# An extra load on the sync queue at the end of the gate projection, from the DRAM spill tensor `ud` into the low-part buffer `xl`

A Trainium2 kernel in raw Bass, reviewed for correctness before it was run.

## The reference

~~~python
import numpy as np
import jax
import jax.numpy as jnp
def _softmax(x, axis=-1):
    return jax.nn.softmax(x, axis=axis)
def _gelu(x):
    return jax.nn.gelu(x, approximate=True)
def _silu(x):
    return jax.nn.silu(x)
def _sigmoid(x):
    return jax.nn.sigmoid(x)
def _layernorm(x, axis=-1, eps=1e-05):
    m = jnp.mean(x, axis=axis, keepdims=True)
    v = jnp.var(x, axis=axis, keepdims=True)
    return (x - m) / jnp.sqrt(v + eps)
def _scatter_add(tgt, idx, src, axis=0):
    return tgt.at[idx].add(src)
def _segment_sum(src, seg, n):
    return jax.ops.segment_sum(src, seg, n)
kernel_name = 'mk_decoder_postln_d1_seqx_r4_d2bd4b'
def setup_inputs(seed: int=0):
    np.random.seed(seed)
    _w = jnp.asarray
    def _rec_inputs():
        import jax
        import jax.numpy as jnp
        _rk = jax.random.key(seed)
        x = 7.22e-05 + 1 * jax.random.normal(jax.random.fold_in(_rk, 1), (4, 1024, 256), jnp.float32)
        _lenS = 1024 - jax.random.randint(jax.random.fold_in(_rk, 7), (4,), 0, max(1, 1024 // 4) + 1, jnp.int32)
        _lenS2 = 154 - jax.random.randint(jax.random.fold_in(_rk, 8), (4,), 0, max(1, 154 // 4) + 1, jnp.int32)
        _ctx_1024P = jax.random.normal(jax.random.fold_in(_rk, 11), (4, 16, 256), jnp.float32)
        _ctx_1024c = jax.random.dirichlet(jax.random.fold_in(_rk, 511), 0.3 * jnp.ones((16,), jnp.float32), (4, 154))
        _ctx_1024t = jnp.einsum('bsk,bkd->bsd', _ctx_1024c, _ctx_1024P)
        _ctx_1024t = _ctx_1024t * jax.lax.rsqrt(jnp.mean(jnp.square(_ctx_1024t)) + 1e-12) * 0.953939
        ctx_1024 = 4.13588e-05 + 0.999923 * (_ctx_1024t + 0.3 * jax.random.normal(jax.random.fold_in(_rk, 611), (4, 154, 256), jnp.float32))
        return (x, ctx_1024)
    x, ctx_1024 = _rec_inputs()
    def _L0_attn_setup():
        import jax, jax.numpy as jnp
        import numpy as np
        HIDDEN = 256
        NUM_HEADS = 16
        HEAD = HIDDEN // NUM_HEADS
        LEFT = 64
        RIGHT = 8
        NUM_POS = LEFT + RIGHT + 1
        key = jax.random.key(seed)
        ks = jax.random.split(key, 10)
        s = 1.0 / np.sqrt(HIDDEN)
        return {'hidden_states': jax.random.normal(ks[0], (4, 512, HIDDEN), jnp.float32), 'Wq': jax.random.normal(ks[1], (HIDDEN, HIDDEN), jnp.float32) * s, 'bq': jax.random.normal(ks[2], (HIDDEN,), jnp.float32) * 0.01, 'Wk': jax.random.normal(ks[3], (HIDDEN, HIDDEN), jnp.float32) * s, 'bk': jax.random.normal(ks[4], (HIDDEN,), jnp.float32) * 0.01, 'Wv': jax.random.normal(ks[5], (HIDDEN, HIDDEN), jnp.float32) * s, 'bv': jax.random.normal(ks[6], (HIDDEN,), jnp.float32) * 0.01, 'Wo': jax.random.normal(ks[7], (HIDDEN, HIDDEN), jnp.float32) * s, 'bo': jax.random.normal(ks[8], (HIDDEN,), jnp.float32) * 0.01, 'dist_emb': jax.random.normal(ks[9], (NUM_POS, HEAD), jnp.float32)}
    _L0_attn_all = _L0_attn_setup()
    _L0_attn_in = {k: v for k, v in _L0_attn_all.items() if k in ('Wq', 'bq', 'Wk', 'bk', 'Wv', 'bv', 'Wo', 'bo', 'dist_emb')}
    del _L0_attn_all
    def _L0_xattn_setup():
        import jax, jax.numpy as jnp
        import numpy as np
        B, SQ, SK, D = (4, 512, 512, 256)
        key = jax.random.key(seed)
        ks = jax.random.split(key, 8)
        s = 1.0 / np.sqrt(D)
        return {'input_seq': jax.random.normal(ks[0], (B, SQ, D), jnp.float32), 'condition_seq': jax.random.normal(ks[1], (B, SK, D), jnp.float32), 'Wq': jax.random.normal(ks[2], (D, D), jnp.float32) * s, 'bq': jnp.zeros((D,), jnp.float32), 'Wk': jax.random.normal(ks[3], (D, D), jnp.float32) * s, 'bk': jnp.zeros((D,), jnp.float32), 'Wv': jax.random.normal(ks[4], (D, D), jnp.float32) * s, 'bv': jnp.zeros((D,), jnp.float32)}
    _L0_xattn_all = _L0_xattn_setup()
    _L0_xattn_in = {k: v for k, v in _L0_xattn_all.items() if k in ('Wq', 'bq', 'Wk', 'bk', 'Wv', 'bv')}
    del _L0_xattn_all
    def _L0_ffn_setup():
        import jax, jax.numpy as jnp
        import numpy as np
        BLOCK = 32
        W_BITS = 4
        ACT_BITS = 16
        def act_qdq(x):
            qmax = 2.0 ** (ACT_BITS - 1) - 1.0
            scale = jnp.maximum(jnp.max(jnp.abs(x)) / qmax, 1e-12)
            return jnp.clip(jnp.round(x / scale), -qmax - 1.0, qmax) * scale
        def fixed_qdq_u16(x):
            scale = 1.0 / 65536.0
            return jnp.clip(jnp.round(x / scale), 0.0, 65535.0) * scale
        def lpbq_dequant(w):
            O, I = w.shape
            qmax = 2.0 ** (W_BITS - 1) - 1.0
            wb = w.reshape(O, I // BLOCK, BLOCK)
            s = jnp.maximum(jnp.max(jnp.abs(wb), axis=-1, keepdims=True) / qmax, 1e-12)
            wq = jnp.clip(jnp.round(wb / s), -qmax - 1.0, qmax) * s
            return wq.reshape(O, I)
        key = jax.random.key(seed)
        k1, k2, k3, k4 = jax.random.split(key, 4)
        B, S, H, I = (2, 1024, 256, 768)
        x = jax.random.normal(k1, (B, S, H), jnp.float32)
        w_gate = jax.random.normal(k2, (I, H), jnp.float32) * 0.02
        w_up = jax.random.normal(k3, (I, H), jnp.float32) * 0.02
        w_down = jax.random.normal(k4, (H, I), jnp.float32) * 0.02
        return {'x': x, 'w_gate': w_gate, 'w_up': w_up, 'w_down': w_down}
    _L0_ffn_all = _L0_ffn_setup()
    _L0_ffn_in = {k: v for k, v in _L0_ffn_all.items() if k in ('w_gate', 'w_up', 'w_down')}
    del _L0_ffn_all
    return {'x': x, 'ctx_1024': ctx_1024, 'L0_attn_Wq': _L0_attn_in['Wq'], 'L0_attn_bq': _L0_attn_in['bq'], 'L0_attn_Wk': _L0_attn_in['Wk'], 'L0_attn_bk': _L0_attn_in['bk'], 'L0_attn_Wv': _L0_attn_in['Wv'], 'L0_attn_bv': _L0_attn_in['bv'], 'L0_attn_Wo': _L0_attn_in['Wo'], 'L0_attn_bo': _L0_attn_in['bo'], 'L0_attn_dist_emb': _L0_attn_in['dist_emb'], 'L0_xattn_Wq': _L0_xattn_in['Wq'], 'L0_xattn_bq': _L0_xattn_in['bq'], 'L0_xattn_Wk': _L0_xattn_in['Wk'], 'L0_xattn_bk': _L0_xattn_in['bk'], 'L0_xattn_Wv': _L0_xattn_in['Wv'], 'L0_xattn_bv': _L0_xattn_in['bv'], 'L0_ffn_w_gate': _L0_ffn_in['w_gate'], 'L0_ffn_w_up': _L0_ffn_in['w_up'], 'L0_ffn_w_down': _L0_ffn_in['w_down']}
def reference(x, ctx_1024, L0_attn_Wq, L0_attn_bq, L0_attn_Wk, L0_attn_bk, L0_attn_Wv, L0_attn_bv, L0_attn_Wo, L0_attn_bo, L0_attn_dist_emb, L0_xattn_Wq, L0_xattn_bq, L0_xattn_Wk, L0_xattn_bk, L0_xattn_Wv, L0_xattn_bv, L0_ffn_w_gate, L0_ffn_w_up, L0_ffn_w_down):
    import jax
    import jax.numpy as jnp
    def _L0_attn_ref(hidden_states, Wq, bq, Wk, bk, Wv, bv, Wo, bo, dist_emb):
        import jax, jax.numpy as jnp
        import numpy as np
        HIDDEN = 256
        NUM_HEADS = 16
        HEAD = HIDDEN // NUM_HEADS
        LEFT = 64
        RIGHT = 8
        NUM_POS = LEFT + RIGHT + 1
        B, L, H = hidden_states.shape
        scale = 1.0 / np.sqrt(HEAD)
        def proj(W, b):
            return (hidden_states @ W.T + b).reshape(B, L, NUM_HEADS, HEAD).transpose(0, 2, 1, 3)
        q = proj(Wq, bq)
        k = proj(Wk, bk)
        v = proj(Wv, bv)
        attn = jnp.einsum('bhld,bhrd->bhlr', q, k) * scale
        dist = jnp.arange(L)[None, :] - jnp.arange(L)[:, None]
        dist = jnp.clip(dist, -LEFT, RIGHT) + LEFT
        pos_emb = dist_emb[dist]
        rel = jnp.einsum('bhld,lrd->bhlr', q, pos_emb) * scale
        attn = jax.nn.softmax(attn + rel, axis=-1)
        out = jnp.einsum('bhlr,bhrd->bhld', attn, v)
        out = out.transpose(0, 2, 1, 3).reshape(B, L, H)
        return out @ Wo.T + bo
    def _L0_xattn_ref(input_seq, condition_seq, Wq, bq, Wk, bk, Wv, bv):
        import jax, jax.numpy as jnp
        import numpy as np
        B, SQ, SK, D = (4, 512, 512, 256)
        q = jnp.einsum('bsd,ed->bse', input_seq, Wq) + bq
        k = jnp.einsum('btd,ed->bte', condition_seq, Wk) + bk
        v = jnp.einsum('btd,ed->bte', condition_seq, Wv) + bv
        scores = jnp.einsum('bse,bte->bst', q, k)
        attn = jax.nn.softmax(scores, axis=-1)
        attended = jnp.einsum('bst,bte->bse', attn, v)
        return attended
    def _L0_ffn_ref(x, w_gate, w_up, w_down):
        import jax, jax.numpy as jnp
        import numpy as np
        BLOCK = 32
        W_BITS = 4
        ACT_BITS = 16
        def act_qdq(x):
            qmax = 2.0 ** (ACT_BITS - 1) - 1.0
            scale = jnp.maximum(jnp.max(jnp.abs(x)) / qmax, 1e-12)
            return jnp.clip(jnp.round(x / scale), -qmax - 1.0, qmax) * scale
        def fixed_qdq_u16(x):
            scale = 1.0 / 65536.0
            return jnp.clip(jnp.round(x / scale), 0.0, 65535.0) * scale
        def lpbq_dequant(w):
            O, I = w.shape
            qmax = 2.0 ** (W_BITS - 1) - 1.0
            wb = w.reshape(O, I // BLOCK, BLOCK)
            s = jnp.maximum(jnp.max(jnp.abs(wb), axis=-1, keepdims=True) / qmax, 1e-12)
            wq = jnp.clip(jnp.round(wb / s), -qmax - 1.0, qmax) * s
            return wq.reshape(O, I)
        x = act_qdq(x)
        up = act_qdq(x @ lpbq_dequant(w_up).T)
        gate = act_qdq(x @ lpbq_dequant(w_gate).T)
        sig = fixed_qdq_u16(jax.nn.sigmoid(gate))
        gate = act_qdq(gate * sig)
        o = act_qdq(gate * up)
        return o @ lpbq_dequant(w_down).T
    x = _layernorm(x + _L0_attn_ref(x, L0_attn_Wq, L0_attn_bq, L0_attn_Wk, L0_attn_bk, L0_attn_Wv, L0_attn_bv, L0_attn_Wo, L0_attn_bo, L0_attn_dist_emb), axis=-1)
    x = _layernorm(x + _L0_xattn_ref(x, ctx_1024, L0_xattn_Wq, L0_xattn_bq, L0_xattn_Wk, L0_xattn_bk, L0_xattn_Wv, L0_xattn_bv), axis=-1)
    x = _layernorm(x + _L0_ffn_ref(x, L0_ffn_w_gate, L0_ffn_w_up, L0_ffn_w_down), axis=-1)
    return x
_drawn_inputs = setup_inputs
def setup_inputs(seed=0):
    import zlib
    import numpy as np
    out = dict(_drawn_inputs(seed))
    spreads = {'L0_xattn_bq': (0.0, 0.1), 'L0_xattn_bk': (0.0, 0.8), 'L0_xattn_bv': (0.0, 0.1)}
    factors = {'L0_attn_bq': 8.0, 'L0_attn_bk': 8.0, 'L0_attn_bo': 2.683}
    for name, (base, spread) in spreads.items():
        noise = np.random.default_rng([zlib.crc32(name.encode()), seed]).standard_normal(out[name].shape)
        drawn = base * np.exp(spread * noise) if base else spread * noise
        out[name] = jnp.asarray(drawn.astype(out[name].dtype))
    for name, factor in factors.items():
        out[name] = (out[name] * factor).astype(out[name].dtype)
    return out
~~~

## The kernel before

This version passed the check below.

Parts that the change does not touch are left out, as marked.

~~~python
import concourse.bass as bass
from concourse import mybir
from contextlib import ExitStack
F32 = mybir.dt.float32
F32R = mybir.dt.float32r
BF16 = mybir.dt.bfloat16
ALU = mybir.AluOpType
ACT = mybir.ActivationFunctionType
AX = mybir.AxisListType
P = 128
B, L, D = 4, 1024, 256
N = B * L
NH, HD = 16, 16
LEFT, RIGHT = 64, 8
NJ = LEFT + RIGHT
G = 4
NIT = B * NH // G
HALF = 512
TL = L // P
PADL = P
TW = PADL + NJ + P
WIN = LEFT + P + RIGHT
ZL = LEFT
STEPS = 32
KR = 6 * HD
NP_BUF = 4
LC = 154
FI = 768
FT = FI // P
NBLK = N // HALF
NSC = 5
EPS = 1e-5
QMAX = 32767.0
U16 = 65536.0
TINY = 1e-12
MAGIC = 1.5 * 2.0 ** 23
RMAX = bass.bass_isa.ReduceOp.max
NR = 4
def self_attention(nc, sem, ad, xT, wqT, wkT, wvT, bq, bk, bv, emb, part_of_row, e_lo, e_hi, ident):
    NT = 2 * NIT
    QS = 3
    NW = 3
    NPR = 3
    NB = 3
    LEAD = 8
    CH = 16
    WRAP = RIGHT
    LP = 184
    NC = LP + NJ
    TWID = NC + P
    WID = 2 * P
    VW = HD + 1
    NEG = -3.0e38
    BLKS = 2 * B
    ROW_AT = {0: 0, 1: 1, 3: 2, 4: 3}
    OUT_AT, SHIFT_AT = 2, 5
    ctx = ExitStack()
    with ctx:
        def sb(name, shape, dt=F32):
            return ctx.enter_context(nc.sbuf_tensor(name, shape, dt))
        def dram(name, shape, dt=F32):
            return nc.dram_tensor(name, shape, dt, kind="Internal").ap()
# ... lines 63 to 66 left out
        psT = ctx.enter_context(nc.psum_tensor("scoresT", [P, NB, HALF], F32))
        psO = ctx.enter_context(nc.psum_tensor("attn_out", [P, HALF], F32))
        psX = ctx.enter_context(nc.psum_tensor("scores_for_max", [P, 2, L], F32))
        idf = sb("idf", [P, P])
        nidb = sb("minus_ident", [P, P], BF16)
        embr = sb("embr", [KR, NJ + 1])
# ... lines 73 to 133 left out
        with ExitStack() as early:
            def sbe(name, shape, dt=F32):
                return early.enter_context(nc.sbuf_tensor(name, shape, dt))
# ... lines 137 to 151 left out
        NCONST = 5 + 6
        A_OUT = (14, 9)
        order = [("row", T, j) for T in range(3) for j in range(4)] + [("shift", 0, 0)]
        FIRST = len(order)
# ... lines 156 to 191 left out
        def _(sp):
# ... lines 193 to 197 left out
            for dst, src in ((wq, wqT.rearrange("(c p) n -> p c n", p=P)),
                             (wk, wkT.rearrange("(c p) n -> p c n", p=P)),
                             (wv, wvT.rearrange("(c p) n -> p c n", p=P))):
                sp.dma_start(dst[:], src).then_inc(s_w, 16)
            for dst, src in ((idf[:], ident), (embr[:], emb), (colb[:, 0:2], bq), (colb[:, 2:4], bk), (bvt[:], bv)):
                sp.dma_start(dst, src).then_inc(s_const, 16)
            for slot, p in enumerate((0, 1, 0, 1, 0, 2)):
# ... lines 205 to 482 left out
        def _(dve):
# ... lines 484 to 505 left out
            link(nc.vector.scalar_tensor_tensor(embS[:], embp[:, 2, :], prow[:, 2:3], embt[:, 0, :], ALU.mult, ALU.add))
            nc.vector.tensor_scalar(nidb[:], idf[:], -1.0, None, ALU.mult).then_inc(s_prep, 1)
            dve.wait_ge(s_ones, 1)
            def remainder(k, n):
# ... lines 510 to 577 left out
        def _(pe):
# ... lines 579 to 619 left out
            def turn_out(T):
                pe.wait_ge(o_copied, T + 1)
                bank = bank_for("out", T, 0)
                for q in range(4):
                    last = nc.tensor.transpose(bank[:, q * P:(q + 1) * P], ot[:, q * P:(q + 1) * P], idf[:])
                last.then_inc(t_full, 1)
            def max_chunk(T, c):
# ... lines 627 to 636 left out
            def scores(T, kt, h):
# ... lines 638 to 659 left out
                for n, (q4, before) in enumerate(near):
                    side = w[:, q4, 0:P] if before else w[:, q4, P:WID]
                    last = mm(bank[:, q4 * P:(q4 + 1) * P], side, idf[:], is_transpose=True, start=False,
                              stop=n == len(near) - 1, skip_group_check=True)
                last.then_inc(t_full, 1)
# ... lines 665 to 709 left out
def decoder_rest(nc, sem, ad, x, ident, woT, bo, ctxT, xwq, xwkT, xwvT, xbq, xbk, xbv, w_up, w_gate, w_down, out):
    h2d = nc.dram_tensor("second_norm", [NBLK, HALF, D], F32, kind="Internal").ap()
    ud = nc.dram_tensor("up_raw", [NBLK, P, FT * HALF], F32, kind="Internal").ap()
    s_held = sem("f_held")
    def hold(eng, s, value):
        eng.wait_ge(s, value)
        eng.sem_inc(s_held, 1)
    def tokens(t, n):
        return t[bass.ds(n, 1)].rearrange("a (q p) d -> p (a q) d", p=P)
    with ExitStack() as ctx:
        def sb(name, shape, dt=F32):
            return ctx.enter_context(nc.sbuf_tensor(name, shape, dt))
        idf = sb("ident_f", [P, P])
        wuT = sb("w_upT", [P, 2, FI])
        wgT = sb("w_gateT", [P, 2, FI])
        wdT = sb("w_downT", [P, FT, D])
        neg_half = sb("neg_half", [P, 1])
        amax = sb("amax", [P, NSC, NBLK])
        top = sb("top", [P, NSC])
        top_all = sb("top_all", [P, NSC])
        step = sb("step", [P, NSC])
        inv = sb("inv", [P, NSC])
        stats = sb("stats", [P, 4, 4, 6])
        mv = sb("mean_var", [P, 4, 4, 2])
        rstd = sb("rstd", [P, 4, 4])
        shift = sb("shift", [P, 4, 4])
        magic = sb("magic", [P, 2])
        coarse = sb("coarse", [P, 1])
        ps = ctx.enter_context(nc.psum_tensor("banks", [P, 8, HALF], F32))
        l_sum = sem("l_sum")
        l_stat = sem("l_stat")
        l_aggr = sem("l_aggr")
        l_eps = sem("l_eps")
        l_rstd = sem("l_rstd")
        s_half = sem("s_half")
        t_top = sem("t_top")
        t_all = sem("t_all")
        t_step = sem("t_step")
        t_coarse = sem("t_coarse")
        t_inv = sem("t_inv")
        def norm_stats(dve, i, hf, h):
            hold(dve, l_sum, i + 1)
            for q in range(4):
                last = nc.vector.bn_stats(stats[:, hf, q, :], h[:, q, :])
            last.then_inc(l_stat, 1)
            hold(dve, l_stat, i + 1)
            for q in range(4):
                last = nc.vector.bn_aggr(mv[:, hf, q, :], stats[:, hf, q, :])
            last.then_inc(l_aggr, 1)
        def norm_rstd(pool, i, hf):
            hold(pool, l_aggr, i + 1)
            nc.gpsimd.tensor_scalar(rstd[:, hf, :], mv[:, hf, :, 1], EPS, None, ALU.add).then_inc(l_eps, 1)
            nc.gpsimd.tensor_scalar(shift[:, hf, :], mv[:, hf, :, 0], -1.0, None, ALU.mult).then_inc(l_eps, 1)
            hold(pool, l_eps, 3 * i + 2)
            nc.gpsimd.tensor_tensor(rstd[:, hf, :], rstd[:, hf, :], neg_half[:].to_broadcast([P, 4]), ALU.pow).then_inc(l_eps, 1)
            hold(pool, l_eps, 3 * i + 3)
            nc.gpsimd.tensor_tensor(shift[:, hf, :], shift[:, hf, :], rstd[:, hf, :], ALU.mult).then_inc(l_rstd, 1)
        def norm_scalar(act, i, hf, h, to):
            hold(act, l_rstd, i + 1)
            for q in range(4):
                last = nc.scalar.activation(to[:, q, :], h[:, q, :], ACT.Identity, bias=shift[:, hf, q:q + 1],
                                            scale=rstd[:, hf, q:q + 1])
            return last
        def norm_apply(dve, i, hf, h, to):
            hold(dve, l_rstd, i + 1)
            for q in range(4):
                last = nc.vector.tensor_scalar(to[:, q, :], h[:, q, :], mv[:, hf, q, 0:1], rstd[:, hf, q:q + 1],
                                               ALU.subtract, ALU.mult)
            return last
        def largest_of(dve, k):
            nc.vector.tensor_reduce(top[:, k:k + 1], amax[:, k, :], AX.X, ALU.max).then_inc(t_top, 1)
        def scale_of(dve, k, unit=1.0, coarse=None):
            dve.wait_ge(t_all, k + 1)
            largest = top_all[:, k:k + 1]
            if coarse is not None:
                nc.vector.tensor_tensor(largest, largest, coarse, ALU.mult).then_inc(t_coarse, 1)
                dve.wait_ge(t_coarse, 2)
            nc.vector.tensor_scalar(step[:, k:k + 1], largest, 1.0 / QMAX, TINY * unit, ALU.mult, ALU.max).then_inc(t_step, 1)
            dve.wait_ge(t_step, k + 1)
            nc.vector.reciprocal(inv[:, k:k + 1], step[:, k:k + 1]).then_inc(t_inv, 1)
            if coarse is not None:
                dve.wait_ge(t_inv, k + 1)
                nc.vector.tensor_tensor(inv[:, k:k + 1], inv[:, k:k + 1], coarse, ALU.mult).then_inc(t_inv, 1)
        def scale_pool(pool, k):
            pool.wait_ge(t_top, k + 1)
            nc.gpsimd.partition_all_reduce(top_all[:, k:k + 1], top[:, k:k + 1], P, RMAX).then_inc(t_all, 1)
        cross_attention(nc, sem, hold, tokens, ad, x, ident, woT, bo, ctxT, xwq, xwkT, xwvT, xbq, xbk, xbv,
                        w_up, w_gate, w_down, h2d, idf, wuT, wgT, wdT, neg_half, magic, s_half, amax, ps,
                        l_sum, norm_stats, norm_rstd, norm_scalar)
        with ExitStack() as feed:
            raw = feed.enter_context(nc.sbuf_tensor("raw", [P, NBLK, FT * HALF], F32))
            ub = feed.enter_context(nc.sbuf_tensor("ub", [P, 2, FT * HALF], F32))
            with ExitStack() as first:
                xqT = first.enter_context(nc.sbuf_tensor("xqT", [P, 2, NBLK, HALF], F32))
                project_gate(nc, sem, hold, tokens, h2d, idf, wgT, magic, step, inv, t_inv, ps, xqT, raw, amax, largest_of, scale_of, scale_pool)
                project_up(nc, sem, hold, wuT, ud, magic, step, inv, t_inv, ps, xqT, raw, ub, amax, largest_of, scale_of, scale_pool)
            down(nc, sem, hold, tokens, h2d, ud, wdT, magic, coarse, t_coarse, step, inv, t_inv, ps, raw, ub, amax,
                 largest_of, scale_of, scale_pool, l_sum, norm_stats, norm_rstd, norm_apply, out)
def cross_attention(nc, sem, hold, tokens, ad, x, ident, woT, bo, ctxT, xwq, xwkT, xwvT, xbq, xbk, xbv,
                    w_up, w_gate, w_down, h2d, idf, wuT, wgT, wdT, neg_half, magic, s_half, amax, ps,
                    l_sum, norm_stats, norm_rstd, norm_scalar):
    with ExitStack() as ctx:
        def sb(name, shape, dt=F32):
            return ctx.enter_context(nc.sbuf_tensor(name, shape, dt))
        wo = sb("wo", [P, 2, D])
        xq_w = sb("xq_w", [P, 2, D])
        xk_w = sb("xk_w", [P, 2, D])
        xv_w = sb("xv_w", [P, 2, D])
        bot = sb("bot", [P, D])
        bvt = sb("xbvt", [P, D])
        bqk = sb("bqk", [P, 4])
        cT = sb("cT", [P, 2, B, LC])
        kx = sb("kx", [P, 2, B, LC])
        kq = sb("kq", [P, 2, B, LC])
        kb = sb("kb", [1, B, LC])
        ones = sb("ones", [1, P])
        vx = sb("vx", [P, 2, B, D])
        at = sb("at", [P, 2, 4, D])
        xt = sb("xt", [P, 2, 4, D])
        atT = sb("atT", [P, 2, 2, HALF])
        h = sb("h", [P, 2, 4, D])
        h1 = sb("h1", [P, 2, 4, D])
        h1T = sb("h1T", [P, 2, 2, HALF])
        hr = sb("hr", [P, 2, 4, D])
        nm = sb("nm", [P, 2, 4])
        e = sb("e", [P, 2, 4, LC])
        esum = sb("esum", [P, 2, 4])
        erec = sb("erec", [P, 2, 4])
        eT = sb("eT", [P, 2, 2, HALF])
        g = sb("g", [P, 2, 4, D])
        h2 = sb("h2", [P, 2, 4, D])
        wn = [sb(f"wn{j}", [P, FT * D]) for j in range(3)]
        ws = [sb(f"ws{j}", [P, FT * D // 32]) for j in range(3)]
        wi = [sb(f"wi{j}", [P, FT * D // 32]) for j in range(3)]
        c_key = sem("c_key")
        c_in = sem("c_in")
        ld = [sem(f"d_ld{j}") for j in range(2)]
        d_st = [sem(f"d_st{j}") for j in range(2)]
        d_t1 = sem("d_t1")
        d_atT = sem("d_atT")
        d_y = sem("d_y")
        d_bo = sem("d_bo")
        d_h1 = sem("d_h1")
        d_t2 = sem("d_t2")
        d_h1T = sem("d_h1T")
        d_hr = sem("d_hr")
        c_q = sem("c_q")
        c_m = sem("c_m")
        d_s = sem("d_s")
        d_nm = sem("d_nm")
        d_e = sem("d_e")
        d_t3 = sem("d_t3")
        d_eT = sem("d_eT")
        d_a = sem("d_a")
        d_rec = sem("d_rec")
        d_h2 = sem("d_h2")
        d_am = sem("d_am")
        c_kv = sem("c_kv")
        c_k = sem("c_k")
        c_v = sem("c_v")
# ... lines 870 to 879 left out
        NC_IN = 6
        TAIL = LC - P
# ... lines 882 to 892 left out
        def _(sp):
# ... lines 894 to 900 left out
            sp.dma_start(bot[:], bo).then_inc(c_in, 16)
            sp.dma_start(idf[:], ident).then_inc(c_in, 16)
            def load(b, before=True):
                for hf in range(2):
# ... lines 905 to 908 left out
                    for gr in range(4):
                        sp.dma_start(at[:, hf, :, gr * G * HD:(gr + 1) * G * HD],
                                     ad[bass.ds(4 * b + gr, 1), hf * HALF:(hf + 1) * HALF, :].rearrange(
                                         "a (q p) d -> p (a q) d", p=P)).then_inc(ld[hf], 16)
                    sp.dma_start(xt[:, hf], tokens(x, n)).then_inc(ld[hf], 16)
            def store(b):
                for hf in range(2):
                    hold(sp, d_h2, 2 * b + hf + 1)
                    sp.dma_start(tokens(h2d, 2 * b + hf), h2[:, hf]).then_inc(d_st[hf], 16)
            load(0, False)
            for j, w in enumerate((w_up, w_gate)):
# ... lines 920 to 930 left out
        def _(pool):
            nc.gpsimd.memset(magic[:, 0:1], MAGIC)
            nc.gpsimd.memset(magic[:, 1:2], -MAGIC)
            nc.gpsimd.memset(ones[:], 1.0)
            nc.gpsimd.memset(neg_half[:], -0.5).then_inc(s_half, 1)
# ... lines 936 to 951 left out
        def _(act):
# ... lines 953 to 1006 left out
            run_steps(act, step_of)
            for j, to in enumerate((wuT, wgT, wdT)):
                w = to[:].rearrange("p a b -> p (a b)")
                for k in range(3):
# ... lines 1011 to 1014 left out
        def _(dve):
# ... lines 1016 to 1038 left out
            def largest(b):
                for hf in range(2):
                    n = 2 * b + hf
                    hold(dve, d_h2, n + 1)
                    nc.vector.tensor_reduce(amax[:, 0, bass.ds(n, 1)], h2[:, hf].rearrange("p q d -> p (q d)"), AX.X, ALU.max,
                                            apply_absolute_value=True).then_inc(d_am, 1)
            def sum_front(b, hf):
# ... lines 1046 to 1086 left out
        def _(pe):
# ... lines 1088 to 1117 left out
            def turn_front(b, hf):
                hold(pe, ld[hf], 16 * 5 * (b + 1))
                for c in range(2):
                    for q in range(4):
                        last = tr(ps[:, 2 * hf + c, q * P:(q + 1) * P], at[:, hf, q, c * P:(c + 1) * P], idf[:])
                last.then_inc(d_t1, 1)
            def project_out(b, hf, before=True):
# ... lines 1125 to 1132 left out
            def step_of(b, before, more):
                for hf in range(2):
                    hold(pe, d_h1, 2 * b + hf + 1)
                    for c in range(2):
                        for q in range(4):
                            last = tr(ps[:, 2 * hf + c, q * P:(q + 1) * P], h1[:, hf, q, c * P:(c + 1) * P], idf[:])
                    last.then_inc(d_t2, 1)
                for hf in range(2):
# ... lines 1141 to 1143 left out
                    for q in range(4):
                        o = (q % 2) * D
                        to = ps[:, 4 + 2 * hf + q // 2, o:o + LC]
                        for c in range(2):
                            mm(to, h1T[:, hf, c, q * P:(q + 1) * P], kq[:, c, bass.ds(b, 1), :].rearrange("p a t -> p (a t)"),
                               start=(c == 0), stop=False)
                        last = mm(to, ones[:], kb[:, bass.ds(b, 1), :].rearrange("p a t -> p (a t)"), start=False, stop=True)
                    last.then_inc(d_s, 1)
                if more:
                    for hf in range(2):
                        turn_front(b + 1, hf)
                    for hf in range(2):
                        project_out(b + 1, hf)
                for hf in range(2):
                    hold(pe, d_e, 2 * b + hf + 1)
                    for q in range(4):
                        tr(ps[:, 2 * hf, q * P:(q + 1) * P], e[:, hf, q, 0:P], idf[:])
                        last = tr(ps[0:TAIL, 2 * hf + 1, q * P:(q + 1) * P], e[:, hf, q, P:LC], idf[:])
                    last.then_inc(d_t3, 1)
                for hf in range(2):
                    hold(pe, d_eT, 2 * b + hf + 1)
                    if more:
                        hold(pe, l_sum, front_norm(b + 1, hf) + 1)
                    for q in range(4):
                        to = ps[:, 4 + 2 * hf + q // 2, (q % 2) * D:(q % 2 + 1) * D]
                        mm(to, eT[:, hf, 0, q * P:(q + 1) * P], vx[:, 0, bass.ds(b, 1), :].rearrange("p a d -> p (a d)"),
                           start=True, stop=False)
                        last = mm(to, eT[0:TAIL, hf, 1, q * P:(q + 1) * P],
                                  vx[0:TAIL, 1, bass.ds(b, 1), :].rearrange("p a d -> p (a d)"), start=False, stop=True)
                    last.then_inc(d_a, 1)
            for hf in range(2):
                turn_front(0, hf)
            for hf in range(2):
                project_out(0, hf, False)
            run_steps(pe, step_of)
            for j in range(3):
                pe.wait_ge(w_deq, j + 1)
                for k in range(3):
                    bank = 3 * j + k
                    if bank >= 4:
                        pe.wait_ge(w_copy, bank - 3)
                    for u in range(4):
                        v = 4 * k + u
                        if j < 2:
                            c, t = v // FT, v % FT
                            src = wn[j][:, t * D + c * P:t * D + (c + 1) * P]
                        else:
                            t, c = v // 2, v % 2
                            src = wn[j][:, c * FI + t * P:c * FI + (t + 1) * P]
                        last = tr(ps[:, bank % 4, u * P:(u + 1) * P], src, idf[:])
                    last.then_inc(w_turn, 1)
def run_pairs(eng, body):
    body(0, 0, False)
    body(1, 1, False)
    with eng.Fori(1, NBLK // 2) as j:
        body(2 * j, 0, True)
        body(2 * j + 1, 1, True)
def run_kept_first(eng, body):
    body(0, NBLK - 2, 0, True)
    body(1, NBLK - 1, 1, True)
    with eng.Fori(0, NBLK // 2 - 1) as j:
        for par in range(2):
            body(2 * j + 2 + par, 2 * j + par, par)
def flat(t, n):
    return t[:, bass.ds(n, 1), :].rearrange("p a n -> p (a n)")
def project_gate(nc, sem, hold, tokens, h2d, idf, wgT, magic, step, inv, t_inv, ps, xqT, raw, amax, largest_of, scale_of, scale_pool):
    with ExitStack() as ctx:
        hb = ctx.enter_context(nc.sbuf_tensor("hb", [P, 2, 4, D], F32))
        wgh = ctx.enter_context(nc.sbuf_tensor("w_gate_high", [P, 2, FI], F32R))
        wgl = ctx.enter_context(nc.sbuf_tensor("w_gate_low", [P, 2, FI], F32R))
        xh = ctx.enter_context(nc.sbuf_tensor("x_high", [P, 2, 2, HALF], F32R))
        xl = ctx.enter_context(nc.sbuf_tensor("x_low", [P, 2, 2, HALF], F32R))
        f_ld = [sem(f"f_ld{j}") for j in range(2)]
        f_x = sem("f_x")
        f_xq = sem("f_xq")
        f_t = sem("f_t")
        f_xqT = sem("f_xqT")
        f_xl = sem("f_xl")
        f_wh = sem("f_wh")
        f_wl = sem("f_wl")
        f_g = sem("f_g")
        f_gc = sem("f_gc")
        f_ga = sem("f_ga")
        block = ctx.enter_context(nc.Block())
        @block.sync
        def _(sp):
            def load(n, par, before):
                if before:
                    hold(sp, f_t, n - 1)
                sp.dma_start(hb[:, par], tokens(h2d, n)).then_inc(f_ld[par], 16)
            run_pairs(sp, load)
        @block.gpsimd
        def _(pool):
            scale_pool(pool, 0)
            scale_pool(pool, 1)
        @block.scalar
        def _(act):
            nc.scalar.activation(wgh[:], wgT[:], ACT.Copy).then_inc(f_wh, 1)
            act.wait_ge(t_inv, 1)
            def quantise(n, par):
                hold(act, f_ld[par], 16 * (n // 2 + 1))
                nc.scalar.activation(hb[:, par], hb[:, par], ACT.Identity, bias=magic[:, 0:1], scale=inv[:, 0:1]).then_inc(f_x, 1)
            def copy(n, par):
                hold(act, f_t, n + 1)
                nc.scalar.activation(xh[:, par], ps[:, 6:8, :], ACT.Copy)
                nc.scalar.activation(xqT[:, :, bass.ds(n, 1), :].rearrange("p c a n -> p c (a n)"),
                                     ps[:, 6:8, :], ACT.Copy).then_inc(f_xqT, 1)
            def copy_gate(n):
                for m in range(FT):
                    hold(act, f_g, FT * n + m + 1)
                    nc.scalar.activation(raw[:, bass.ds(n, 1), m * HALF:(m + 1) * HALF].rearrange("p a n -> p (a n)"),
                                         ps[:, m, :], ACT.Copy).then_inc(f_gc, 1)
            quantise(0, 0)
            copy(0, 0)
            quantise(1, 1)
            copy(1, 1)
            with act.Fori(0, NBLK // 2 - 1) as j:
                for par in range(2):
                    quantise(2 * j + 2 + par, par)
                    copy_gate(2 * j + par)
                    copy(2 * j + 2 + par, par)
            copy_gate(NBLK - 2)
            copy_gate(NBLK - 1)
        @block.vector
        def _(dve):
            largest_of(dve, 0)
            scale_of(dve, 0)
            dve.wait_ge(f_wh, 1)
            nc.vector.tensor_tensor(wgl[:], wgT[:], wgh[:].bitcast(F32), ALU.subtract).then_inc(f_wl, 1)
            def quantise(n, par):
                hold(dve, f_x, n + 1)
                nc.vector.tensor_scalar(hb[:, par], hb[:, par], MAGIC, step[:, 0:1], ALU.subtract, ALU.mult).then_inc(f_xq, 1)
            def low_part(n, par):
                hold(dve, f_xqT, n + 1)
                nc.vector.tensor_tensor(xl[:, par], xqT[:, :, bass.ds(n, 1), :].rearrange("p c a n -> p c (a n)"),
                                        xh[:, par].bitcast(F32), ALU.subtract).then_inc(f_xl, 1)
            def largest(n):
                hold(dve, f_gc, FT * n + FT)
                nc.vector.tensor_reduce(amax[:, 1, bass.ds(n, 1)], flat(raw, n), AX.X, ALU.max,
                                        apply_absolute_value=True).then_inc(f_ga, 1)
            quantise(0, 0)
            low_part(0, 0)
            quantise(1, 1)
            low_part(1, 1)
            with dve.Fori(0, NBLK // 2 - 1) as j:
                for par in range(2):
                    quantise(2 * j + 2 + par, par)
                    low_part(2 * j + 2 + par, par)
                    largest(2 * j + par)
            largest(NBLK - 2)
            largest(NBLK - 1)
            dve.wait_ge(f_ga, NBLK)
            largest_of(dve, 1)
            scale_of(dve, 1)
        @block.tensor
        def _(pe):
            mm = nc.tensor.matmul
            def turn(n, par, before):
# ... lines 1302 to 1304 left out
                for c in range(2):
                    for q in range(4):
                        last = nc.tensor.transpose(ps[:, 6 + c, q * P:(q + 1) * P], hb[:, par, q, c * P:(c + 1) * P], idf[:])
                last.then_inc(f_t, 1)
            def products(n, par, before):
                hold(pe, f_xl, n + 1)
                for m in range(FT):
                    if before:
                        hold(pe, f_gc, FT * (n - 1) + m + 1)
                    cols = slice(m * P, (m + 1) * P)
                    terms = [(w[:, c, cols], v[:, par, c]) for w, v in ((wgl, xh), (wgh, xl), (wgh, xh)) for c in range(2)]
                    for k, (w, v) in enumerate(terms):
                        last = mm(ps[:, m, :], w, v, start=(k == 0), stop=(k == len(terms) - 1))
# ... lines 1318 to 1331 left out
def project_up(nc, sem, hold, wuT, ud, magic, step, inv, t_inv, ps, xqT, raw, ub, amax, largest_of, scale_of, scale_pool):
    with ExitStack() as ctx:
        sg = ctx.enter_context(nc.sbuf_tensor("sg", [P, 2, FT * HALF], F32))
# ... lines 1335 to 1347 left out
        def _(sp):
            def store(n, par):
                hold(sp, u_copied, FT * n + FT)
                sp.dma_start(ud[bass.ds(n, 1)].rearrange("a p n -> (a p) n"), ub[:, par]).then_inc(u_st[par], 16)
            with sp.Fori(0, NBLK // 2 - 1) as j:
                for par in range(2):
# ... lines 1354 to 1357 left out
        def _(pool):
            scale_pool(pool, 2)
            scale_pool(pool, 3)
        @block.scalar
        def _(act):
            def round_gate(n):
                nc.scalar.activation(flat(raw, n), flat(raw, n), ACT.Identity, bias=magic[:, 0:1], scale=inv[:, 1:2]).then_inc(g_r, 1)
            def step_of(n, par, before, more=True):
                if more:
# ... lines 1367 to 1370 left out
                for m in range(FT):
                    if m == 0:
                        hold(act, g_q, n + 1)
                        if before:
                            hold(act, g_g2, n - 1)
                        nc.scalar.activation(sg[:, par], flat(raw, n), ACT.Sigmoid).then_inc(g_sig, 1)
                    if m == 3:
                        hold(act, g_clip, n + 1)
                        nc.scalar.activation(sg[:, par], sg[:, par], ACT.Identity, bias=magic[:, 0:1]).then_inc(g_sr, 1)
                    hold(act, u_full, FT * n + m + 1)
                    nc.scalar.activation(ub[:, par, m * HALF:(m + 1) * HALF], ps[:, m, :], ACT.Copy).then_inc(u_copied, 1)
# ... lines 1382 to 1390 left out
        def _(dve):
            def dequantise(n):
                hold(dve, g_r, n + 1)
                nc.vector.tensor_scalar(flat(raw, n), flat(raw, n), MAGIC, step[:, 1:2], ALU.subtract, ALU.mult).then_inc(g_q, 1)
            def largest_up(n, par):
                hold(dve, u_copied, FT * n + FT)
                nc.vector.tensor_reduce(amax[:, 3, bass.ds(n, 1)], ub[:, par], AX.X, ALU.max, apply_absolute_value=True).then_inc(u_max, 1)
            def step_of(n, par, before=True, more=True):
                hold(dve, g_sig, n + 1)
# ... lines 1400 to 1405 left out
                hold(dve, g_sr, n + 1)
                nc.vector.scalar_tensor_tensor(flat(raw, n), w, MAGIC, flat(raw, n), ALU.subtract, ALU.mult).then_inc(g_g2, 1)
                hold(dve, g_g2, n + 1)
                nc.vector.tensor_reduce(amax[:, 2, bass.ds(n, 1)], flat(raw, n), AX.X, ALU.max, apply_absolute_value=True).then_inc(g_a2, 1)
            dequantise(0)
            step_of(0, 0, False)
# ... lines 1412 to 1417 left out
            dve.wait_ge(g_a2, NBLK)
            largest_of(dve, 2)
            largest_up(NBLK - 1, 1)
            dve.wait_ge(u_max, NBLK)
            largest_of(dve, 3)
            scale_of(dve, 2, U16)
            scale_of(dve, 3)
        @block.tensor
        def _(pe):
            def products(n, before):
                for m in range(FT):
                    if before:
                        hold(pe, u_copied, FT * (n - 1) + m + 1)
                    for c in range(2):
                        last = nc.tensor.matmul(ps[:, m, :], wuT[:, c, m * P:(m + 1) * P],
                                                xqT[:, c, bass.ds(n, 1), :].rearrange("p a n -> p (a n)"), start=(c == 0), stop=(c == 1))
                    last.then_inc(u_full, 1)
            products(0, False)
            with pe.Fori(1, NBLK) as n:
                products(n, True)
def down(nc, sem, hold, tokens, h2d, ud, wdT, magic, coarse, t_coarse, step, inv, t_inv, ps, raw, ub, amax,
         largest_of, scale_of, scale_pool, l_sum, norm_stats, norm_rstd, norm_apply, out):
    with ExitStack() as ctx:
        work = ctx.enter_context(nc.sbuf_tensor("work", [P, 2, FT * HALF], F32))
        res = ctx.enter_context(nc.sbuf_tensor("res", [P, 2, 4, D], F32))
# ... lines 1443 to 1457 left out
        def _(sp):
            def load_up(n, par):
                hold(sp, p_o, n + 1)
                sp.dma_start(ub[:, par], ud[bass.ds(n, 1)].rearrange("a p n -> (a p) n")).then_inc(p_ld[par], 16)
            with sp.Fori(0, NBLK // 2 - 1) as j:
                for par in range(2):
                    load_up(2 * j + par, par)
            def load(n, par, before):
                if before:
                    hold(sp, o_fin, n - 1)
                    sp.dma_start(tokens(out, n - 2), res[:, par]).then_inc(o_st[par], 16)
                    hold(sp, o_st[par], 16 * (n // 2))
                sp.dma_start(res[:, par], tokens(h2d, n)).then_inc(o_ld[par], 16)
            run_pairs(sp, load)
            for par in range(2):
                sp.wait_ge(o_fin, NBLK - 1 + par)
                sp.dma_start(tokens(out, NBLK - 2 + par), res[:, par]).then_inc(o_st[par], 16)
            for par in range(2):
                sp.wait_ge(o_st[par], 8 * NBLK)
        @block.gpsimd
        def _(pool):
            scale_pool(pool, 4)
            run_pairs(pool, lambda n, par, before: norm_rstd(pool, 2 * NBLK + n, par))
        @block.scalar
        def _(act):
            def multiply(k, n, par, kept=False):
                nc.scalar.activation(flat(raw, n), flat(raw, n), ACT.Identity, bias=magic[:, 0:1], scale=inv[:, 2:3]).then_inc(p_g, 1)
                if not kept:
                    hold(act, p_ld[par], 16 * (n // 2 + 1))
                nc.scalar.activation(ub[:, par], ub[:, par], ACT.Identity, bias=magic[:, 0:1], scale=inv[:, 3:4]).then_inc(p_u, 1)
                if par == 0:
                    hold(act, p_g, k + 1)
                    nc.scalar.activation(flat(raw, n), flat(raw, n), ACT.Identity, bias=magic[:, 1:2]).then_inc(p_gi, 1)
            run_kept_first(act, multiply)
            act.wait_ge(t_inv, NSC + 1)
            with act.Fori(0, NBLK) as n:
                nc.scalar.activation(flat(raw, n), flat(raw, n), ACT.Identity, bias=magic[:, 0:1], scale=inv[:, 4:5]).then_inc(o_r, 1)
        @block.vector
        def _(dve):
            nc.vector.tensor_scalar(coarse[:], step[:, 2:3], step[:, 3:4], 1.0 / U16, ALU.mult, ALU.mult).then_inc(t_coarse, 1)
            def multiply(k, n, par, kept=False):
                if par == 0:
                    hold(dve, p_gi, k // 2 + 1)
                else:
                    hold(dve, p_g, k + 1)
                    nc.vector.tensor_scalar(flat(raw, n), flat(raw, n), MAGIC, None, ALU.subtract).then_inc(p_odd, 1)
                    hold(dve, p_odd, k // 2 + 1)
                hold(dve, p_u, k + 1)
                nc.vector.scalar_tensor_tensor(flat(raw, n), ub[:, par], MAGIC, flat(raw, n), ALU.subtract, ALU.mult).then_inc(p_o, 1)
                hold(dve, p_o, k + 1)
                nc.vector.tensor_reduce(amax[:, 4, bass.ds(n, 1)], flat(raw, n), AX.X, ALU.max, apply_absolute_value=True).then_inc(p_a, 1)
            run_kept_first(dve, multiply)
            dve.wait_ge(p_a, NBLK)
            dve.wait_ge(t_coarse, 1)
            largest_of(dve, 4)
            scale_of(dve, 4, 1.0, coarse[:])
            def down_in(n, par, before):
                hold(dve, o_r, n + 1)
                if before:
                    hold(dve, o_ps, n - 1)
                nc.vector.tensor_scalar(work[:, par], flat(raw, n), MAGIC, step[:, 4:5], ALU.subtract, ALU.mult).then_inc(o_q, 1)
            def finish(n, par):
                hold(dve, o_ps, n + 1)
# ... lines 1521 to 1548 left out
def build(nc, xT, wqT, wkT, wvT, bq, bk, bv, emb, part_of_row, e_lo, e_hi, ident,
          x, woT, bo, ctxT, xwq, xwkT, xwvT, xbq, xbk, xbv, w_up, w_gate, w_down, out):
    with ExitStack() as sems:
        def sem(name):
            return sems.enter_context(nc.semaphore(name))
        ad = nc.dram_tensor("attn_all", [NIT, L, G * HD], F32, kind="Internal").ap()
        self_attention(nc, sem, ad, xT, wqT, wkT, wvT, bq, bk, bv, emb, part_of_row, e_lo, e_hi, ident)
        decoder_rest(nc, sem, ad, x, ident, woT, bo, ctxT, xwq, xwkT, xwvT, xbq, xbk, xbv, w_up, w_gate, w_down, out)
def kernel(**inputs):
# ... lines 1558 to 1568 left out
    arrays = {
        "xT": a["x"].reshape(N, D).T, "wqT": by_dim(a["L0_attn_Wq"].T), "wkT": by_dim(a["L0_attn_Wk"].T), "wvT": a["L0_attn_Wv"].T,
        "bq": by_dim(a["L0_attn_bq"]).reshape(2, P).T, "bk": by_dim(a["L0_attn_bk"]).reshape(2, P).T,
        "bv": np.broadcast_to(a["L0_attn_bv"], (P, D)), "emb": np.tile(e.T, (6, 1)), "part_of_row": part_of_row,
        "e_lo": np.tile(np.repeat(e[0], G), 2).reshape(P, 1), "e_hi": np.tile(np.repeat(e[NJ], G), 2).reshape(P, 1),
# ... lines 1574 to 1582 left out
    for name in arrays:
        arrays[name] = np.ascontiguousarray(arrays[name])
        args.append(nc.dram_tensor(name, arrays[name].shape, mybir.dt.from_np(arrays[name].dtype), kind="ExternalInput").ap())
    args.append(nc.dram_tensor("result", [NBLK, HALF, D], F32, kind="ExternalOutput").ap())
# ... lines 1587 to 1590 left out
~~~

## The change

The change hands `ud` to `project_gate` and has the sync engine issue one more transfer after its eight block loads. It moves the first 1024 columns of 16 partitions of `ud[0]` into the first half of `xl`, viewed as plain float32 so that the hardware queue need not cast. The transfer reuses the load semaphore `f_ld[0]`, so no new semaphore or buffer is needed and the compute engines keep their programs.

~~~diff
--- before.py
+++ after.py
@@ -800,9 +800,9 @@
             raw = feed.enter_context(nc.sbuf_tensor("raw", [P, NBLK, FT * HALF], F32))
             ub = feed.enter_context(nc.sbuf_tensor("ub", [P, 2, FT * HALF], F32))
             with ExitStack() as first:
                 xqT = first.enter_context(nc.sbuf_tensor("xqT", [P, 2, NBLK, HALF], F32))
-                project_gate(nc, sem, hold, tokens, h2d, idf, wgT, magic, step, inv, t_inv, ps, xqT, raw, amax, largest_of, scale_of, scale_pool)
+                project_gate(nc, sem, hold, tokens, ud, h2d, idf, wgT, magic, step, inv, t_inv, ps, xqT, raw, amax, largest_of, scale_of, scale_pool)
                 project_up(nc, sem, hold, wuT, ud, magic, step, inv, t_inv, ps, xqT, raw, ub, amax, largest_of, scale_of, scale_pool)
             down(nc, sem, hold, tokens, h2d, ud, wdT, magic, coarse, t_coarse, step, inv, t_inv, ps, raw, ub, amax,
                  largest_of, scale_of, scale_pool, l_sum, norm_stats, norm_rstd, norm_apply, out)
 def cross_attention(nc, sem, hold, tokens, ad, x, ident, woT, bo, ctxT, xwq, xwkT, xwvT, xbq, xbk, xbv,
@@ -1205,9 +1205,9 @@
         for par in range(2):
             body(2 * j + 2 + par, 2 * j + par, par)
 def flat(t, n):
     return t[:, bass.ds(n, 1), :].rearrange("p a n -> p (a n)")
-def project_gate(nc, sem, hold, tokens, h2d, idf, wgT, magic, step, inv, t_inv, ps, xqT, raw, amax, largest_of, scale_of, scale_pool):
+def project_gate(nc, sem, hold, tokens, ud, h2d, idf, wgT, magic, step, inv, t_inv, ps, xqT, raw, amax, largest_of, scale_of, scale_pool):
     with ExitStack() as ctx:
         hb = ctx.enter_context(nc.sbuf_tensor("hb", [P, 2, 4, D], F32))
         wgh = ctx.enter_context(nc.sbuf_tensor("w_gate_high", [P, 2, FI], F32R))
         wgl = ctx.enter_context(nc.sbuf_tensor("w_gate_low", [P, 2, FI], F32R))
@@ -1231,8 +1231,9 @@
                 if before:
                     hold(sp, f_t, n - 1)
                 sp.dma_start(hb[:, par], tokens(h2d, n)).then_inc(f_ld[par], 16)
             run_pairs(sp, load)
+            sp.dma_start(xl[0:16, 0].bitcast(F32), ud[0, 0:16, 0:1024].rearrange("p (c n) -> p c n", c=2)).then_inc(f_ld[0], 16)
         @block.gpsimd
         def _(pool):
             scale_pool(pool, 0)
             scale_pool(pool, 1)
~~~

## The check

The check is the build for the chip, then a run in the instruction-level simulator with its race detector on. The run must end, and the outputs must be finite and agree with the reference within bounds. The ways it can end:

A. it passes
B. a data race: two accesses to the same memory (SBUF, PSUM or DRAM) that nothing orders, a PSUM bank conflict among them
C. a semaphore race: a wait that different increments can meet, or an increment or clear that is not ordered with a wait and can change what the wait sees
D. deadlock or hang: instructions wait on each other for ever, whether the build finds the cycle, the simulator stops, or the run times out
E. NaN or inf turns up in an output or on the way
F. wrong values: finite, but they differ from the reference by more than the check allows
G. a read of memory that was never written or still holds another tile's data, or an access out of bounds
H. the build refuses the kernel: no space, an operand or instruction that the hardware rules do not allow, or a check of the builder such as low-precision accumulation
I. the chip stops the program with an error

## The review, before the run

Only one instruction is new, so the question is what orders its read, its write and its increment. Here `NBLK` is 8 and `FT` is 6.

**When it is issued.** `run_pairs(sp, load)` ends with `load(7, 1, True)`, whose only wait is `hold(sp, f_t, n - 1)`, so `f_t >= 6`. That means the transposes of blocks 0 to 5 are done. Blocks 6 and 7 are not yet turned, and the products of block 4 need not have run. The sync engine then issues the new transfer with no wait of its own.

**The write to `xl[0:16, 0]`.** Slot 0 belongs to the even blocks.
- The vector engine writes it in `low_part(4, 0)` and `low_part(6, 0)`. The tensor engine reads it in `products(4)` and `products(6)` as the `(wgh, xl)` terms.
- `low_part(4)` precedes `quantise(5)` in the vector program. `f_xq` therefore orders it before `turn(5)`, and so before the transfer.
- `products(2)` is also earlier. `copy(4)` follows `copy_gate(2)` in the scalar program, and `turn(5)` needs the banks that `copy(4)` frees.
- Nothing orders `products(4)`. It waits for `f_xl >= 5`, which is already met when `f_t` reaches 6. The tensor engine can read `xl[:, 0]` at the third matmul of `m = 0` while the transfer is in flight.
- `low_part(6)` and `products(6)` are unordered against it too, since no engine waits for its completion.

This is a write against a read of the same SBUF bytes with no semaphore between them. It is the place that deserves the least trust.

**The semaphore `f_ld[0]`.** Loads 0, 2, 4 and 6 bring it to 64, and the scalar engine waits for 16, 32, 48 and 64. The new transfer takes it to 80.
- The wait for 64 in `quantise(6, 0)` follows `copy(5)` in the scalar program. It is not ordered before the new increment, because `f_t >= 6` says nothing about load 6 having landed.
- The Trainium skill, in "DMA: Bandwidth & Descriptors", warns that two transfers in flight on one semaphore can meet a wait with mixed increments. That is possible here, so the wait no longer proves that `hb[:, 0]` holds block 6. This is a second, independent fault.

**The source.** `ud` is an internal DRAM tensor first stored in `project_up`, so the transfer reads memory never written, which the simulator fills with NaN. If it lands during `products(4)`, NaN goes through the matmuls into `raw`, unless a direct check stops the run first. The later store `ud[bass.ds(n, 1)]` in `project_up` is also unordered by any completion wait against this read.

**After the block.** No instruction waits for `f_ld[0] >= 80`. `xl` is released when `project_gate` exits.

**Checked and safe.**
- Shapes agree: both sides are `[16, 2, 512]`, inside their tensors.
- The bitcast makes both sides float32, so no casting transfer is asked of a hardware queue.
- Argument order matches between call and definition.
- No wait loses an increment, so no deadlock is visible.
- PSUM use and the loads of `hb` are unchanged.

**Build.** A float32 write into a buffer that float32r matmuls read might be refused by a rounding check. Nothing shown establishes such a check.

**Which comes first.** `products(4)` can start as soon as `turn(5)` ends, about when the transfer is issued. Its conflict on `xl` should surface before the scalar wait for 64, which follows `copy(5)`. It should also precede NaN in `raw`. If the hidden tensor program turns block 6 before `products(4)`, the semaphore fault comes earlier. A direct check on the unwritten source could also come first.

Chances: A 2%, B 51%, C 18%, D 1%, E 7%, F 2%, G 12%, H 6%, I 1%.

Forecast: B

## The result

The version produced NaN or inf.

~~~text
NonfiniteError: up_raw has 16384 nan elements, 100%
~~~

## Why

**The fault.** `decoder_rest` creates the source of the new transfer with `ud = nc.dram_tensor("up_raw", [NBLK, P, FT * HALF], F32, kind="Internal").ap()`. It is neither an input nor filled at creation. The only writer shown is the store in `project_up`, `sp.dma_start(ud[bass.ds(n, 1)].rearrange("a p n -> (a p) n"), ub[:, par])`. `decoder_rest` calls `project_gate` before `project_up`, and the added line is in `project_gate`:

`sp.dma_start(xl[0:16, 0].bitcast(F32), ud[0, 0:16, 0:1024].rearrange("p (c n) -> p c n", c=2)).then_inc(f_ld[0], 16)`

When the sync engine reaches it, after its eight block loads, no byte of `ud` has been stored. The simulator fills such memory with NaN.

**The arithmetic of the message.** "up_raw has 16384 nan elements, 100%" names the DRAM tensor. The slice `ud[0, 0:16, 0:1024]` has 16 × 1024 = 16384 elements. The whole tensor has 8 × 128 × 3072 = 3145728, and one block, the unit that the store in `project_up` and the load in `down` move, has 393216. So the count fits the added transfer's source view and none of the other accesses shown. "100%" says that every element read was NaN, as it must be for a region never stored.

**The order of events.** The message names the source, not `x_low`, `raw` or an output. It fits a finiteness check on the operand of the transfer itself. No matmul had to consume the data, so the report does not depend on whether `products(4)` or `low_part(6)` meets the bytes written to `xl`.

**What else is wrong with the line.** The destination is live. `products` reads `xl` through `(wgl, xh), (wgh, xl), (wgh, xh)`, and `low_part` rewrites the same slot for even blocks. The sync engine's last wait, `hold(sp, f_t, n - 1)` with `n` = 7, orders neither the last even block's low part nor its products against the transfer. The increment goes to `f_ld[0]`, on which the scalar engine still waits for 64 in `quantise(6, 0)`, so increments of the new transfer can stand in for those of load 6. The run reported neither.

**The repair.** None is shown. The smallest is to delete the added `sp.dma_start` line (not run in this form). That leaves the earlier program apart from an unused argument, and the earlier program passed the check. It removes the unwritten read, the write into `xl` and the extra increments together. The added `ud` argument in the call and the definition moves no data and has nothing to do with the failure.

Storing something into `ud` first would remove the NaN but leave the other two exposures, so it would only silence this message. If the transfer must stay, it also needs a source already written, a destination that no engine still uses when it is issued, an increment that cannot stand in for those of load 6 (for example its own semaphore, or an issue ordered after the scalar engine's wait for 64), and a wait for completion (not run).

**Not settled.** The race detector's verdict on `xl` and `f_ld[0]` is unknown, because the run ended first. The message does not say how far the other engines had gone.

## On a chip

The NaN comes from the simulator's fill; what unwritten DRAM holds on a chip is not shown. The code shows that whatever it holds could overwrite 16 partitions of a slot of `xl` that `products` still reads, and so give wrong gate values. The Trainium skill's "DMA: Bandwidth & Descriptors" says that a transfer's data is known to have landed once its completion semaphore has its full increment, and nothing here waits properly on this one; no chip run is shown.

## The review in hindsight

The review named the cause but chose another letter. It wrote that "`ud` is an internal DRAM tensor first stored in `project_up`, so the transfer reads memory never written, which the simulator fills with NaN."

The step that went wrong was the ranking. "If it lands during `products(4)`, NaN goes through the matmuls into `raw`" is not what happened, since the message names the source, and the review placed E by that longer path: the conflict on `xl` "should also precede NaN in `raw`." It also noted "A direct check on the unwritten source could also come first", but gave E 7% and G 12% against 51% for B.

The code already separated the two faults. The unwritten read depends on no timing: `project_gate` precedes the only store, so every run of the line reads 16384 unwritten elements. The conflict on `xl` needs an access by another engine as well, from `low_part` or from `products` in a tensor program partly left out. A transfer also has to read its source before it can write that data to `xl`. Ranking the certain and earlier event above the one that needs another engine's access would have favoured the unwritten source, with the choice between E and G still to be made.

The findings on `xl` for block 6 and on `f_ld[0]` follow from the code shown; whether `products(4)` comes after `turn(5)` in the tensor program is in lines left out. This run tested none of them.

## What to carry to other kernels

When a change adds a read of an internal DRAM tensor, find the first store to it in program order before studying the destination. An unwritten source can fail at the transfer itself, whatever becomes of the data afterwards. When one line has several faults, put the one that needs no timing and acts earliest first. Compare the element count in a finiteness message with the sizes of the access patterns, for it can single out the instruction.
